# A change to a kernel

A Trainium2 kernel in raw Bass. Each change is traced through the code before it is run; then its result is given, and at the end why.

## The inputs

From the reference program:

~~~python
kernel_name = 'mk_early_fusion_d2_tok_img768_r4_1d703c'
~~~

The reference program's inputs, by name, type and shape:

~~~text
x: float32 [32, 3, 128, 128]
txt: float32 [32, 32, 192]
L0_tok_weight: float32 [192, 3, 16, 16]
L0_tok_move_bias: float32 [3]
L0_attn_Wq: float32 [192, 192]
L0_attn_bq: float32 [192]
L0_attn_Wk: float32 [192, 192]
L0_attn_bk: float32 [192]
L0_attn_Wv: float32 [192, 192]
L0_attn_bv: float32 [192]
L0_attn_Wo: float32 [192, 192]
L0_attn_bo: float32 [192]
L0_ffn_slots: float32 [64, 192]
L0_ffn_scale: float32 [64]
L0_ffn_fc1_weight: float32 [64, 192, 768]
L0_ffn_fc1_bias: float32 [64, 768]
L0_ffn_fc2_weight: float32 [64, 768, 192]
L0_ffn_fc2_bias: float32 [64, 192]
L0_ffn_norm_weight: float32 [192]
L1_attn_Wq: float32 [192, 192]
L1_attn_Wk: float32 [192, 192]
L1_attn_Wv: float32 [192, 192]
L1_ffn_Wr: float32 [192, 8]
L1_ffn_W1: float32 [8, 192, 768]
L1_ffn_b1: float32 [8, 768]
L1_ffn_W2: float32 [8, 768, 192]
L1_ffn_b2: float32 [8, 192]
~~~

## The kernel

This version passes the check below. Parts that the changes do not touch are left out, as marked.

~~~python
from contextlib import ExitStack
import itertools
import numpy as np
import concourse.bass as bass
from concourse import mybir
F32 = mybir.dt.float32
BF16 = mybir.dt.bfloat16
F32R = mybir.dt.float32r
ALU = mybir.AluOpType
ACT = mybir.ActivationFunctionType
AX = mybir.AxisListType
B = 32
T_IMG, T_TXT = 64, 32
T = T_IMG + T_TXT
D = 192
HALF = D // 2
PATCH, CIN = 16, 3
KP = CIN * PATCH * PATCH
KC = KP // 128
NH, DH = 12, 16
HH = NH // 2
HPAD = 32
# ... lines 23 to 27 left out
NS = 64
F = 768
FC = F // 128
GS = 8
NGR = NS // GS
SC = 4
SH = NS // 2
KQ = D // 64
UNIT = 2 * KQ * F
NEARLY = 6
NU = NEARLY + 1
PER = 4
NE = 8
# ... lines 41 to 53 left out
def item(eng, sem, b, per=1):
    eng.wait_ge(sem, b * per + per)
def reused(eng, sem, b, depth, per=1):
    if not isinstance(b, int) or b >= depth:
        eng.wait_ge(sem, b * per - (depth - 1) * per)
def steps(eng, n, stages, unroll=UNROLL, depth=UNROLL):
    last = max(lag for _, lag in stages)
    first = -(-(last + depth) // unroll) * unroll
# ... lines 62 to 66 left out
    with eng.Fori(first // unroll, end) as j:
# ... lines 68 to 70 left out
    for t in range(end * unroll, n + last):
# ... lines 72 to 91 left out
def build(nc, A):
    with ExitStack() as ctx:
# ... lines 94 to 96 left out
        def sb(name, shape, dt=F32):
            return ctx.enter_context(nc.sbuf_tensor(name, shape, dt))
        g.ident = sb("ident", [128, 128])
# ... lines 100 to 117 left out
        g.s_ring = [sem(f"s_ring{i}") for i in range(NU)]
        psum = ctx.enter_context(nc.psum_tensor("psum", [128, 8, 512], F32))
        g.ps = psum
        with ExitStack() as lists:
            def small(name, shape):
                return lists.enter_context(nc.sbuf_tensor(name, shape, F32))
            with ExitStack() as layer0:
# ... lines 125 to 128 left out
                g.slT = small0("slT", [HALF, 2, NS])
                with ExitStack() as weights:
                    def weight(name, shape):
                        return weights.enter_context(nc.sbuf_tensor("a_" + name, shape, F32))
                    g.a0 = dict(wqk=weight("wqk", [HALF + 1, 2, 2 * D]), wv=weight("wv", [HALF + 1, 2, D]),
                                wo=weight("wo", [128, 2, D]), bo=weight("bo", [T, D]), hmask=weight("hmask", [HALF, 2]),
                                sl=weight("sl", [NS, D]), sl_scale=weight("sl_scale", [NS, 1]))
# ... lines 136 to 142 left out
            g.lg = small("t_lg", [T, B, NE])
# ... lines 144 to 172 left out
def expert_weights(nc, g, held):
# ... lines 174 to 185 left out
    g.w_pairs = pairs[:, :, :, :].rearrange("p two k (e d) -> p two k e d", e=NE)
# ... lines 187 to 191 left out
def use_order():
    pairs = [(0, 0)]
    for gr in range(NGR):
        if gr + 1 < NGR:
# ... lines 196 to 200 left out
def load_unit(sp, A, g, u):
    gr, part = ORDER[u]
    src = A["slot_w1"][2 * gr + part] if part < 2 else A["slot_w2"][2 * gr + part - 2]
    sp.dma_start(g.ring[u % NU], src).then_inc(g.s_ring[u % NU], 16)
def load_attention0(sp, A, g):
    w = g.a0
    sp.dma_start(w["sl"][:, :], A["slots"]).then_inc(g.s_slw, 16)
    sp.dma_start(w["sl_scale"][:, :], A["slot_scale"].unsqueeze(1)).then_inc(g.s_slw, 16)
    sp.dma_start(g.nw[:, :], A["norm_w"].unsqueeze(0).broadcast_to([T, D])).then_inc(g.s_slw, 16)
# ... lines 210 to 214 left out
    sp.dma_start(w["bo"][:, :], A["a0_bo"].unsqueeze(0).broadcast_to([T, D])).then_inc(g.s_w0, 16)
    sp.dma_start(w["hmask"][:, :], A["head_mask"]).then_inc(g.s_w0, 16)
def embed(nc, A, g):
    NT = B * T_IMG
    CH = 512
    NCH = NT // CH
    TPC = CH // 128
    SPC = CH // T_IMG
    NRAW = 3
    with ExitStack() as ctx:
        def sem(name):
            return g.phase_sem(name)
        def sb(name, shape, dt=F32):
            return ctx.enter_context(nc.sbuf_tensor(name, shape, dt))
# ... lines 229 to 243 left out
        def _(sp):
# ... lines 245 to 247 left out
            for c in range(NCH):
                if c >= NRAW:
                    sp.wait_ge(s_sign, KC * (c - NRAW + 1))
                sp.dma_start(x_raw[:, c % NRAW, :, :],
                             A["x_patches"][:, :, c * CH:(c + 1) * CH].rearrange("k p n -> p k n")).then_inc(s_x[c], 16)
                if c == 0:
                    sp.dma_start(g.h[T_IMG:T, :, :], A["txt"].rearrange("b t d -> t b d")).then_inc(s_txt, 16)
            sp.dma_start(g.ident[:, :], A["ident"]).then_inc(g.s_const, 16)
            load_attention0(sp, A, g)
        @block.gpsimd
        def _(pool):
            pool.memset(ones[:, :], 1.0 / KP).then_inc(s_ones, 1)
            pool.wait_ge(s_w, 48)
            for c in range(NCH):
                item(pool, s_sign, c, KC)
                tok = x_sign[:, :, c * CH:(c + 1) * CH].rearrange("p k (q j) -> p k q j", j=8)[:, :, :, 0]
                row = x_sign[0:CIN * PATCH, 0, c * CH:(c + 1) * CH].rearrange("p (b i j) -> p b i j", i=8, j=8)
                pool.tensor_scalar(row[:, :, 0, :], row[:, :, 0, :], 0.0, None, ALU.mult).then_inc(s_row, 1)
                item(pool, s_row, c)
                pool.tensor_tensor(tok, tok, keep[:, :].unsqueeze(2).broadcast_to([128, KC, CH // 8]),
                                   ALU.mult).then_inc(s_edge, 1)
        @block.scalar
        def _(act):
# ... lines 271 to 274 left out
            for c in range(NCH):
                act.wait_ge(s_x[c], 16)
                for k in range(KC):
                    act.activation(x_sign[:, k, c * CH:(c + 1) * CH], x_raw[:, c % NRAW, k, :],
# ... lines 279 to 281 left out
        def _(pe):
# ... lines 283 to 288 left out
            with pe.Fori(0, NCH) as c:
                item(pe, s_edge, c)
                for u in range(TPC):
                    pe.wait_ge(s_out, c * (2 * TPC) + 2 * (u + 1))
                    for k in range(KC):
                        mm = pe.matmul(g.ps[:, u, 0:D], x_sign[:, k, bass.ds(c * CH + u * 128, 128)],
# ... lines 295 to 297 left out
        def _(v):
# ... lines 299 to 302 left out
            def scale_tiles(c):
                for u in range(TPC):
                    v.wait_ge(s_tile, c * TPC + u + 1)
                    for i in range(2):
                        b = c * (2 * TPC) + 2 * u + i
                        v.tensor_tensor(g.h[0:T_IMG, bass.ds(b, 1), :],
                                        g.ps[64 * i:64 * i + 64, u, 0:D].unsqueeze(1),
                                        sf[64 * i:64 * i + 64, :].unsqueeze(1), ALU.mult).then_inc(s_out, 1)
# ... lines 311 to 319 left out
def attention0(nc, A, g):
    with ExitStack() as ctx:
        def sem(name):
            return g.phase_sem("a_" + name)
        def sb(name, shape, dt=F32):
            return ctx.enter_context(nc.sbuf_tensor("a_" + name, shape, dt))
# ... lines 326 to 338 left out
        sl_junk = sb("sl_junk", [NS, D])
        sl_n = sb("sl_n", [NS, 4])
# ... lines 341 to 349 left out
        slT_ps = g.ps[0:HALF, 7, 0:2 * NS].rearrange("p (k s) -> p k s", k=2)
# ... lines 351 to 363 left out
        def _(pool):
# ... lines 365 to 368 left out
            def norm_input(b, i):
                reused(pool, s_xTp, b, 2)
                pool.tensor_scalar(xn[:, i % 2, :].unsqueeze(1), g.h[:, bass.ds(b, 1), :], g.rstd[:, bass.ds(b, 1)],
                                   g.nmr[:, bass.ds(b, 1)], ALU.mult, ALU.add).then_inc(s_xn, 1)
            def add_bias(b, i):
                item(pool, s_xn, b)
                hb = g.h[:, bass.ds(b, 1), :]
                pool.tensor_tensor(hb, hb, bo[:, :].unsqueeze(1), ALU.add).then_inc(s_bo, 1)
# ... lines 377 to 421 left out
        def _(v):
            def residual(b, i):
# ... lines 424 to 426 left out
                v.tensor_tensor(hb, bank_out.unsqueeze(1), hb, ALU.add).then_inc(s_res, 1)
# ... lines 428 to 433 left out
            def subtract(b, i):
                item(v, s_mx, b)
                reused(v, s_pTp, b, 2, NG)
                v.tensor_tensor(p[:, i % 2, :, :].rearrange("p (r h) t -> p r h t", r=NG), scores,
                                mx[:, i % 2, :].rearrange("p (r h) -> p r h", r=NG).unsqueeze(3).broadcast_to([T, NG, HG, T]),
                                ALU.subtract).then_inc(s_sub, 1)
            def divide(b, i):
# ... lines 441 to 447 left out
                v.tensor_tensor(packed[:, :, 0:NG, :], turned[:, :, :, 0:DH].rearrange("p r n d -> p n r d"),
                                recip[:, :, :].rearrange("p r n -> p n r").unsqueeze(3).broadcast_to([128, TB, NG, DH]),
# ... lines 450 to 466 left out
        def _(pe):
            pe.wait_ge(g.s_const, 16)
            pe.wait_ge(s_sl, 4)
            for k in range(2):
                mm = pe.transpose(slT_ps[:, k, :], sl[:, k * HALF:(k + 1) * HALF], g.ident[0:NS, 0:NS])
# ... lines 472 to 475 left out
            def transpose_x(b, i):
# ... lines 477 to 479 left out
                for hf in range(2):
                    mm = pe.transpose(bank_x[0:HALF, hf * T:(hf + 1) * T], xn[:, i % 2, hf * HALF:(hf + 1) * HALF],
                                      g.ident[0:T, 0:T])
# ... lines 483 to 503 left out
            def score(b, i):
                item(pe, s_ks, b)
                reused(pe, s_sub, b, 1)
                for hf in range(2):
                    for r in range(NG):
                        rows = slice(HPAD * r, HPAD * r + HPAD)
                        mm = pe.matmul(g.ps[0:T, 3 + r, 2 * hf * T:2 * (hf + 1) * T], qT[rows, i % 2, hf, :],
                                       kT[rows, i % 2, hf, :, :].rearrange("p a t -> p (a t)"), start=True, stop=True,
                                       tile_position=(HPAD * r, 0))
                mm.then_inc(s_sc, 1)
            def turn(b, i, r):
                for j in range(HG):
                    mm = pe.transpose(bank_pT[r][:, j * T:(j + 1) * T], p[:, i % 2, r * HG + j, :], g.ident[0:T, 0:T])
                mm.then_inc(s_pTp, 1)
            def turn_first(b, i):
                item(pe, s_exp, b)
                reused(pe, s_pTs, b, 1, NG)
                turn(b, i, 0)
                turn(b, i, 1)
            def turn_last(b, i):
                pe.wait_ge(s_pTs, b * NG + 1)
                turn(b, i, 2)
            def values(b, i):
                item(pe, s_vs, b)
                item(pe, s_pTs, b, NG)
                reused(pe, s_res, b, 1)
                reused(pe, s_oTs, b, 1)
                for r in range(NG):
                    for j in range(HG):
                        mm = pe.matmul(bank_oT[HPAD * j:HPAD * (j + 1), r, :], vv[:, i, head_at(r, j), :], pT[:, r, j, :],
                                       start=True, stop=True, tile_position=(0, HPAD * j))
                mm.then_inc(s_oTp, 1)
            def output(b, i):
                item(pe, s_oTs, b)
                reused(pe, s_res, b, 1)
                for c in range(2):
                    mm = pe.matmul(bank_out, oT[:, c, :], wo[:, c, :], start=(c == 0), stop=(c == 1))
                mm.then_inc(s_op, 1)
            steps(pe, B, [(values, 4), (score, 2), (transpose_x, 0), (turn_first, 3), (output, 4), (project_q, 1), (turn_last, 3),
                          (project_kv, 1)])
            pe.wait_ge(s_sub, B)
            keep_clock(pe, g, 3)
def soft_moe(nc, A, g):
    with ExitStack() as ctx:
        def sb(name, shape, dt=F32):
            return ctx.enter_context(nc.sbuf_tensor("m_" + name, shape, dt))
        g.yT = sb("yT", [128, KQ, SH, B])
        g.combT = sb("combT", [128, B, T])
        dispatch(nc, A, g)
        g.y2 = sb("y2", [128, B, D])
        slot_ffn(nc, A, g)
        combine(nc, A, g)
def keep_clock(pe, g, n, cols=N_CLOCK):
    pe.wait_ge(g.s_ring[0], 16)
    for _ in range(n):
        pe.matmul(g.ps[:, 3, 0:cols], g.ident[:, :], g.ring[0][:, 0:cols], start=True, stop=True)
def dispatch(nc, A, g):
    NP = B // 2
    CH = 4
    NQ = B // CH
    with ExitStack() as ctx:
        def sem(name):
            return g.phase_sem("d_" + name)
        def sb(name, shape, dt=F32):
            return ctx.enter_context(nc.sbuf_tensor("d_" + name, shape, dt))
        u = sb("u", [T, B, D])
        junk = sb("junk", [T, D])
        xT = sb("xT", [HALF, 2, 2, 2, T])
        lg = sb("lg", [T, B, NS])
# ... lines 573 to 578 stand in the diff
        lg_scale = sb("lg_scale", [T, B])
        ss = sb("ss", [T, B])
        root = sb("root", [T, 2, B])
        t_ms = sb("t_ms", [T, B])
        s_bn = sem("bn")
        (s_neg, s_u, s_sq, s_xTp, s_xTs, s_raw, s_ms, s_root, s_chain, s_scales, s_lg, s_lgT, s_cmx, s_csub, s_cexp,
         s_csum, s_crs, s_c, s_dmx, s_dsub, s_dexp, s_dsum, s_drs, s_d, s_dTp, s_cTp, s_dTs, s_cTs, s_yp, s_ys) = (
             sem(n) for n in ("neg", "u", "sq", "xTp", "xTs", "raw", "ms", "root", "chain", "scales", "lg", "lgT",
                              "cmx", "csub", "cexp", "csum", "crs", "c", "dmx", "dsub", "dexp", "dsum", "drs", "d",
                              "dTp", "cTp", "dTs", "cTs", "yp", "ys"))
        b_x = [g.ps[0:HALF, i, 0:4 * T].rearrange("p (b k t) -> p b k t", b=2, k=2) for i in range(2)]
        raw = g.ps[0:T, 4:8, :].rearrange("p n (b s) -> p (n b) s", s=NS)
        b_lgT = g.ps[0:NS, 0, 0:CH * T].rearrange("p (b t) -> p b t", b=CH)
        b_dT = g.ps[0:T, 1, 0:CH * NS].rearrange("p (b s) -> p b s", b=CH)
        b_cT = g.ps[:, 2, 0:CH * T].rearrange("p (b t) -> p b t", b=CH)
        b_y = g.ps[:, 3, 0:CH * KQ * SH].rearrange("p (b k s) -> p b k s", b=CH, k=KQ)
        block = ctx.enter_context(nc.Block())
        def wide(small, n):
            return small.unsqueeze(2).broadcast_to([small.shape[0], small.shape[1], n])
        def chunk(q):
            return slice(q * CH, (q + 1) * CH)
        @block.vector
        def _(v):
            v.tensor_scalar(neg_mean[:, :], g.lnt[:, 0, :], -0.5, None, ALU.mult).then_inc(s_neg, 1)
            v.tensor_tensor(t_ms[:, :], g.rstd[:, :], g.rstd[:, :], ALU.mult).then_inc(s_chain, 1)
            v.wait_ge(s_chain, 1)
            v.tensor_scalar(t_ms[:, :], t_ms[:, :], -EPS, 1.0 + EPS, ALU.mult, ALU.add).then_inc(s_ms, 1)
            v.wait_ge(s_neg, 1)
            def centre(b, i):
                v.scalar_tensor_tensor(u[:, b, :], g.h[:, b, :], neg_mean[:, b:b + 1], g.nw[:, :],
                                       ALU.add, ALU.mult).then_inc(s_u, 1)
            def spread(b, i):
                if b % 2 == 1:
                    item(v, s_u, b)
                    v.bn_stats(g.stats[:, b, :], u[:, b, :]).then_inc(s_bn, 1)
            few_steps(B, [(centre, 0), (spread, 1)])
            odd = g.stats[:, :, :].rearrange("p (q two) s -> p q two s", two=2)[:, :, 1, :]
            m_a, m_b, var = (g.lnt[:, i, 0:NP] for i in range(1, 4))
            v.wait_ge(s_bn, NP)
            v.tensor_tensor(m_a, odd[:, :, 1], odd[:, :, 1], ALU.mult).then_inc(s_bn, 1)
            v.tensor_tensor(m_b, odd[:, :, 4], odd[:, :, 4], ALU.mult).then_inc(s_bn, 1)
            v.tensor_tensor(var, odd[:, :, 2], odd[:, :, 5], ALU.add).then_inc(s_bn, 1)
            v.wait_ge(s_bn, NP + 3)
            v.tensor_tensor(m_a, m_a, m_b, ALU.add).then_inc(s_bn, 1)
            v.wait_ge(s_bn, NP + 4)
            v.scalar_tensor_tensor(ss[:, :].rearrange("p (q two) -> p q two", two=2)[:, :, 1], m_a, D / 2, var,
                                   ALU.mult, ALU.add).then_inc(s_bn, 1)
            v.wait_ge(s_root, 1)
            v.reciprocal(in_scale[:, :], root[:, 0, :]).then_inc(s_chain, 1)
            v.wait_ge(s_chain, 2)
            v.tensor_tensor(in_scale[:, :], in_scale[:, :], g.rstd[:, :], ALU.mult).then_inc(s_chain, 1)
            v.wait_ge(s_chain, 3)
            v.wait_ge(s_root, 2)
            v.tensor_tensor(ss[:, :], in_scale[:, :], root[:, 1, :], ALU.mult).then_inc(s_chain, 1)
            v.wait_ge(s_chain, 4)
            v.tensor_scalar(ss[:, :], ss[:, :], EPS, None, ALU.max).then_inc(s_chain, 1)
            v.wait_ge(s_chain, 5)
            v.reciprocal(lg_scale[:, :], ss[:, :]).then_inc(s_chain, 1)
            v.wait_ge(s_chain, 6)
            v.tensor_tensor(lg_scale[:, :], lg_scale[:, :], in_scale[:, :], ALU.mult).then_inc(s_scales, 1)
            v.wait_ge(s_scales, 1)
            v.wait_ge(s_raw, NP)
            def logits(q, i):
                v.tensor_tensor(lg[:, chunk(q), :], raw[:, chunk(q), :], wide(lg_scale[:, chunk(q)], NS),
                                ALU.mult).then_inc(s_lg, 1)
                item(v, s_lg, q)
                reused(v, s_csub, q, 2)
                v.tensor_reduce(cs[:, i, 0, :], lg[:, chunk(q), :], AX.X, ALU.max).then_inc(s_cmx, 1)
            def dispatch_max(q, i):
                item(v, s_lgT, q)
                v.tensor_reduce(dsm[:, i, 0, :], b_lgT, AX.X, ALU.max).then_inc(s_dmx, 1)
                item(v, s_dmx, q)
                reused(v, s_dTp, q, 2)
                v.tensor_tensor(dm[:, i, :, :], b_lgT, wide(dsm[:, i, 0, :], T), ALU.subtract).then_inc(s_dsub, 1)
            def combine_sum(q, i):
                item(v, s_cexp, q)
                v.tensor_reduce(cs[:, i, 1, :], lg[:, chunk(q), :], AX.X, ALU.add).then_inc(s_csum, 1)
                item(v, s_csum, q)
                reused(v, s_c, q, 2)
                v.reciprocal(cs[:, i, 2, :], cs[:, i, 1, :]).then_inc(s_crs, 1)
            def dispatch_sum(q, i):
                item(v, s_dexp, q)
                v.tensor_reduce(dsm[:, i, 1, :], dm[:, i, :, :], AX.X, ALU.add).then_inc(s_dsum, 1)
                item(v, s_dsum, q)
                reused(v, s_d, q, 2)
                v.reciprocal(dsm[:, i, 2, :], dsm[:, i, 1, :]).then_inc(s_drs, 1)
            def scale_turned(q, i):
                item(v, s_dTp, q)
                reused(v, s_yp, q, 2)
                v.tensor_tensor(dT[:, i, :, :], b_dT, wide(in_scale[:, chunk(q)], NS), ALU.mult).then_inc(s_dTs, 1)
            few_steps(NQ, [(dispatch_max, 1), (logits, 0), (scale_turned, 2), (dispatch_sum, 1), (combine_sum, 1)])
        @block.gpsimd
        def _(pool):
            def combine_sub(q, i):
                item(pool, s_cmx, q)
                item(pool, s_lgT, q)
                pool.tensor_tensor(lg[:, chunk(q), :], lg[:, chunk(q), :], wide(cs[:, i, 0, :], NS),
# ... lines 676 to 682 stand in the diff
                pool.tensor_tensor(dm[:, i, :, :], dm[:, i, :, :], wide(dsm[:, i, 2, :], T), ALU.mult).then_inc(s_d, 1)
            few_steps(NQ, [(combine_sub, 0), (scale_d, 1), (scale_c, 1)])
        @block.scalar
        def _(act):
            act.wait_ge(s_ms, 1)
            act.activation(root[:, 0, :], t_ms[:, :], ACT.Sqrt).then_inc(s_root, 1)
            def x_copy(q, i):
                item(act, s_xTp, q)
                reused(act, s_raw, q, 2)
                act.activation(xT[:, i % 2, :, :, :], b_x[i % 2], ACT.Copy).then_inc(s_xTs, 1)
            def square(q, i):
                act.wait_ge(s_u, q * 2 + 1)
                act.activation(junk[:, :].unsqueeze(1), u[:, bass.ds(q * 2, 1), :], ACT.Square,
                               accum_out=ss[:, bass.ds(q * 2, 1)]).then_inc(s_sq, 1)
                act.wait_ge(s_sq, q + 1)
            steps(act, NP, [(x_copy, 1), (square, 0)])
            act.wait_ge(s_bn, NP + 5)
            act.activation(root[:, 1, :], ss[:, :], ACT.Sqrt).then_inc(s_root, 1)
            def combine_exp(q, i):
                item(act, s_csub, q)
                act.activation(lg[:, chunk(q), :], lg[:, chunk(q), :], ACT.Exp).then_inc(s_cexp, 1)
            def dispatch_exp(q, i):
                item(act, s_dsub, q)
                act.activation(dm[:, i, :, :], dm[:, i, :, :], ACT.Exp).then_inc(s_dexp, 1)
            def turned_copy(q, i):
                item(act, s_cTp, q)
                act.activation(g.combT[:, chunk(q), :], b_cT, ACT.Copy).then_inc(s_cTs, 1)
            def y_copy(q, i):
                item(act, s_yp, q)
                act.activation(g.yT[:, :, :, chunk(q)].rearrange("p k s b -> p b k s"), b_y,
                               ACT.Copy).then_inc(s_ys, 1)
            few_steps(NQ, [(dispatch_exp, 1), (combine_exp, 1), (turned_copy, 2), (y_copy, 3)])
        @block.tensor
        def _(pe):
            def transpose_x(q, i):
                item(pe, s_u, q, 2)
                reused(pe, s_xTs, q, 2)
                for b in range(2):
                    for k in range(2):
                        mm = pe.transpose(b_x[i % 2][:, b, k, :], u[:, q * 2 + b, k * HALF:(k + 1) * HALF],
                                          g.ident[0:T, 0:T])
                mm.then_inc(s_xTp, 1)
            def products(q, i):
                item(pe, s_xTs, q)
                for b in range(2):
                    for k in range(2):
                        mm = pe.matmul(raw[:, q * 2 + b, :], xT[:, i % 2, b, k, :], g.slT[:, k, :], start=(k == 0), stop=(k == 1))
                mm.then_inc(s_raw, 1)
            def transpose_logits(q, i):
                item(pe, s_lg, q)
                reused(pe, s_dsub, q, 1)
                for b in range(CH):
                    mm = pe.transpose(b_lgT[:, b, :], lg[:, q * CH + b, :],
                                      g.ident[0:T, 0:T])
                mm.then_inc(s_lgT, 1)
            def transpose_weights(q, i):
                item(pe, s_d, q)
                reused(pe, s_dTs, q, 1)
                for b in range(CH):
                    mm = pe.transpose(b_dT[:, b, :], dm[:, i, b, :], g.ident[0:NS, 0:NS])
                mm.then_inc(s_dTp, 1)
# ... lines 744 to 752 stand in the diff
                reused(pe, s_ys, q, 1)
                for b in range(CH):
                    for k in range(KQ):
                        for r in range(2):
                            mm = pe.matmul(b_y[64 * r:64 * r + 64, b, k, :], u[:, q * CH + b, 64 * k:64 * k + 64],
                                           dT[:, i, b, SH * r:SH * (r + 1)], start=True, stop=True,
                                           tile_position=(0, 64 * r))
                mm.then_inc(s_yp, 1)
            def fill(q, i):
                if q < CH:
                    keep_clock(pe, g, 1, N_CLOCK // 2)
            keep_clock(pe, g, 4)
            few_steps(NP, [(transpose_x, 0), (fill, 0), (products, 1)])
            few_steps(NQ, [(transpose_logits, 0), (transpose_weights, 2), (gather, 3)])
def slot_ffn(nc, A, g):
    with ExitStack() as ctx:
        def sem(name):
            return g.phase_sem("f_" + name)
        def sb(name, shape, dt=F32):
            return ctx.enter_context(nc.sbuf_tensor("f_" + name, shape, dt))
        NCK = 2 * FC
        N2 = F // 2
        hid = sb("hid", [128, 2, F])
# ... lines 776 to 782 stand in the diff
        s_y2 = sem("y2")
        s_put = [sem(f"put_{i}") for i in range(2)]
        b_h = [[g.ps[:, 2 * n + r, 0:N2] for r in range(2)] for n in range(2)]
        b_hT = [g.ps[:, 4 + q, :] for q in range(3)]
        b_y = [g.ps[:, 7, r * D:(r + 1) * D] for r in range(2)]
        g.ring.append(g.y2[:, :, :].rearrange("p b d -> p (b d)")[:, 0:UNIT])
        assert ORDER[NU * (NGR * PER // NU) - 1] == (NGR - 1, 1)
# ... lines 790 to 801 stand in the diff
                sp.dma_start(by_group[gr].rearrange("c b r d -> (c b) r d"),
                             y2g[:, gr % 2, :, :]).then_inc(s_put[gr % 2], 16)
            for u in range(NU, NGR * PER):
                gr, part = ORDER[u - NU]
                if part < 2:
                    sp.wait_ge(s_h1, 2 * gr + 2)
                else:
                    sp.wait_ge(s_y2p, 2 * gr + part - 1)
                load_unit(sp, A, g, u)
# ... lines 811 to 822 stand in the diff
        @block.gpsimd
# ... lines 824 to 830 stand in the diff
            def evacuate(gr):
                for n in range(2):
                    act.wait_ge(s_h1, 2 * gr + n + 1)
                    if gr >= 1:
                        act.wait_ge(s_hTp, 3 * gr)
                    act.activation(hid[:, 0, n * N2:(n + 1) * N2], b_h[n][0], ACT.Copy).then_inc(s_hid_a, 1)
            def gelu(gr):
                for q in range(3):
                    act.wait_ge(s_hb, 3 * gr + q + 1)
                    piece = hT[:, gr % 2, 4 * q:4 * q + 4, :]
                    act.activation(piece, piece, ACT.Gelu).then_inc(s_gelu, 1)
            evacuate(0)
            for gr in range(NGR):
                gelu(gr)
                if gr + 1 < NGR:
                    evacuate(gr + 1)
            put_last(act, 1)
            act.wait_ge(s_y2, (NGR + 1) * 16)
        @block.vector
        def _(v):
            def evacuate(gr):
                for n in range(2):
                    v.wait_ge(s_h1, 2 * gr + n + 1)
                    if gr >= 1:
                        v.wait_ge(s_hTp, 3 * gr)
                    v.tensor_copy(hid[:, 1, n * N2:(n + 1) * N2], b_h[n][1]).then_inc(s_hid_v, 1)
            def add_bias(gr):
                for q in range(3):
                    v.wait_ge(s_hTp, 3 * gr + q + 1)
                    if gr >= 2:
                        v.wait_ge(s_y2p, 2 * (gr - 1))
                    v.tensor_tensor(hT[:, gr % 2, 4 * q:4 * q + 4, :].rearrange("p k (c b) -> p k c b", c=SC),
                                    b_hT[q].rearrange("p (k c b) -> p k c b", k=4, c=SC),
                                    b1[:, gr, 4 * q:4 * q + 4, :].unsqueeze(3).broadcast_to([128, 4, SC, B]),
                                    ALU.add).then_inc(s_hb, 1)
            def y_copy(gr):
                v.wait_ge(s_y2p, 2 * gr + 2)
                if gr >= 2:
                    v.wait_ge(s_put[gr % 2], 16 * (gr // 2))
                v.tensor_copy(y2g[:, gr % 2, :, :], g.ps[:, 7, 0:2 * D].rearrange("p (r d) -> p r d", r=2)).then_inc(s_y2s, 1)
            v.wait_ge(s_b1, 16)
            evacuate(0)
            for gr in range(NGR):
                add_bias(gr)
                if gr + 1 < NGR:
                    evacuate(gr + 1)
                y_copy(gr)
        @block.tensor
        def _(pe):
            def landed(gr, part):
                u = TURN[gr, part]
                pe.wait_ge(g.s_ring[u % NU], 16 * (u // NU + 1))
                return g.ring[u % NU]
            def first(gr):
                w1 = [landed(gr, i).rearrange("p (c k f) -> p c k f", c=2, k=KQ) for i in range(2)]
# ... lines 886 to 888 left out
                for n in range(2):
                    for k in range(KQ):
                        for c in range(SC):
                            for r in range(2):
                                rows = slice(64 * r, 64 * r + 64)
                                mm = pe.matmul(b_h[n][r][B * c:B * (c + 1), :], g.yT[rows, k, NGR * c + gr, :],
                                               w1[c // 2][rows, c % 2, k, n * N2:(n + 1) * N2],
                                               start=(k == 0), stop=(k == KQ - 1), tile_position=(64 * r, B * c))
                    mm.then_inc(s_h1, 1)
            def turn(gr):
                pe.wait_ge(s_hid_a, 2 * gr + 2)
                pe.wait_ge(s_hid_v, 2 * gr + 2)
                for q in range(3):
                    if gr >= 1:
                        pe.wait_ge(s_hb, 3 * (gr - 1) + q + 1)
                    for m in range(4):
                        r, k = (4 * q + m) // FC, (4 * q + m) % FC
                        mm = pe.transpose(b_hT[q][:, 128 * m:128 * (m + 1)], hid[:, r, 128 * k:128 * (k + 1)], g.ident[:, :])
                    mm.then_inc(s_hTp, 1)
            def second(gr):
                for r in range(2):
# ... lines 910 to 913 left out
                    for k in range(FC):
                        for c in range(SC):
                            mm = pe.matmul(b_y[r][B * c:B * (c + 1), :], hT[:, gr % 2, FC * r + k, B * c:B * (c + 1)],
                                           w2[:, c, k, :], start=(k == 0), stop=(k == FC - 1), tile_position=(0, B * c))
                    mm.then_inc(s_y2p, 1)
            first(0)
            for gr in range(NGR):
                turn(gr)
                if gr + 1 < NGR:
                    first(gr + 1)
                second(gr)
def combine(nc, A, g):
    NB = 8
    with ExitStack() as ctx:
        def sem(name):
            return g.phase_sem("c_" + name)
        s_mm, s_res, s_st, s_ln = (sem(n) for n in ("mm", "res", "st", "ln"))
        block = ctx.enter_context(nc.Block())
        @block.tensor
        def _(pe):
            for b in range(B):
                if b >= NB:
                    pe.wait_ge(s_res, b - NB + 1)
                pe.matmul(g.ps[0:T, b % NB, 0:D], g.combT[:, b, :], g.y2[:, b, :], start=True, stop=True).then_inc(s_mm, 1)
# ... lines 938 to 951 left out
def attention1(nc, A, g):
    with ExitStack() as ctx:
        def sem(name):
            return g.phase_sem("b_" + name)
        def sb(name, shape, dt=F32):
            return ctx.enter_context(nc.sbuf_tensor("b_" + name, shape, dt))
# ... lines 958 to 975 left out
        s_keep, s_hTp, s_hTs, s_gp, s_gs, s_ones, s_cs = (
            sem(n) for n in ("keep", "hTp", "hTs", "gp", "gs", "ones", "cs"))
# ... lines 978 to 1008 left out
        def _(v):
            def rotate(b, i):
# ... lines 1011 to 1015 left out
                pair = b_qk.rearrange("p (n two) -> p n two", two=2)
                out = rb[:, k, :].rearrange("p (n two) -> p n two", two=2)
# ... lines 1018 to 1032 left out
            def residual(b, i):
# ... lines 1034 to 1037 left out
                v.scalar_tensor_tensor(hn[:, i, :].unsqueeze(1), b_o.unsqueeze(1), sc[:, i, 3:4], g.h[:, bass.ds(b, 1), :],
# ... lines 1039 to 1042 left out
            def gate_copy(b, i):
                item(v, s_gp, b)
                v.tensor_copy(g.lg[:, bass.ds(b, 1), :], b_g.unsqueeze(1)).then_inc(s_gs, 1)
# ... lines 1046 to 1052 left out
        def _(pool):
            pool.memset(ones[:, :], 1.0).then_inc(s_ones, 1)
            def keep(b, i):
                item(pool, s_res, b)
                pool.tensor_copy(g.h[:, bass.ds(b, 1), :], hn[:, i, :].unsqueeze(1)).then_inc(s_keep, 1)
# ... lines 1058 to 1118 left out
        def _(pe):
            def transpose_x(b, i):
                item(pe, s_xn, b)
                reused(pe, s_xTs, b, 1)
                for k in range(2):
                    mm = pe.transpose(b_x[:, k, :], xn[:, i % 2, k * HALF:(k + 1) * HALF], g.ident[0:T, 0:T])
                mm.then_inc(s_xTp, 1)
            def transpose_qk(b, i):
                item(pe, s_rot, b)
                reused(pe, s_rTs, b, 1)
                for m in range(4):
                    mm = pe.transpose(b_rT[:, m, :], ra[:, i % 2, m * HALF:(m + 1) * HALF], g.ident[0:T, 0:T])
                mm.then_inc(s_rTp, 1)
            def transpose_p(b, i):
                item(pe, s_exp, b)
                reused(pe, s_pTs, b, 1)
                pe.transpose(b_pT, p[:, i % 2, :], g.ident[0:T, 0:T]).then_inc(s_pTp, 1)
# ... lines 1136 to 1159 left out
            def turn_h(b, i):
# ... lines 1161 to 1163 left out
                for k in range(2):
                    mm = pe.transpose(b_hT[:, k, :], hn[:, i, k * HALF:(k + 1) * HALF], g.ident[0:T, 0:T])
# ... lines 1166 to 1180 left out
def route(nc, A, g):
    with ExitStack() as ctx:
        def sem(name):
            return g.phase_sem("r1_" + name)
        def sb(name, shape, dt=F32):
            return ctx.enter_context(nc.sbuf_tensor("r1_" + name, shape, dt))
        iota, padrow, before, tokid = g.iota, g.padrow, g.before, g.tokid
# ... lines 1188 to 1240 left out
        def _(pool):
# ... lines 1242 to 1252 left out
            for q in range(NP):
# ... lines 1254 to 1256 left out
                pool.tensor_tensor(info[:, q % 2, :, 1, :], occ, tokid[:, cols].unsqueeze(2).broadcast_to([T, PART, NTILES]),
                                   ALU.mult).then_inc(s_info, 1)
                pool.tensor_tensor(info[:, q % 2, :, 3, :], occ, c_lo[:, q // half, cols].bitcast(F32).unsqueeze(
                    2).broadcast_to([T, PART, NTILES]), ALU.mult).then_inc(s_info, 1)
# ... lines 1261 to 1276 left out
        def _(v):
# ... lines 1278 to 1282 left out
            def wide(x, n):
                return x.unsqueeze(2).broadcast_to([x.shape[0], x.shape[1], n])
            v.wait_ge(g.s_rw, 64)
            v.wait_ge(s_ones, 1)
            link(v.tensor_tensor(g.lg[:, :, :], g.lg[:, :, :], wide(g.rstd[:, :], NE), ALU.mult))
            link(v.tensor_tensor(key[:, :, :], wide(g.nmr[:, :], NE),
                                 g.colsum[:, :].unsqueeze(1).broadcast_to([T, B, NE]), ALU.mult))
            link(v.tensor_tensor(g.lg[:, :, :], g.lg[:, :, :], key[:, :, :], ALU.add))
            experts = iota[0:T, 0:NE].unsqueeze(1).broadcast_to([T, B, NE])
            for k in range(2):
                src = g.lg if k == 0 else lg2
                link(v.tensor_reduce(m[:, k, :], src[:, :, :], AX.X, ALU.max))
                link(v.tensor_tensor(key[:, :, :], src[:, :, :], wide(m[:, k, :], NE), ALU.is_equal))
                link(v.scalar_tensor_tensor(key[:, :, :], key[:, :, :], -float(NE), experts, ALU.mult, ALU.add))
                link(v.tensor_reduce(place[:, 0, :], key[:, :, :], AX.X, ALU.min))
                link(v.tensor_tensor(oh[:, k, :, :], key[:, :, :], wide(place[:, 0, :], NE), ALU.is_equal))
                if k == 0:
                    link(v.scalar_tensor_tensor(lg2[:, :, :], oh[:, 0, :, :], -1e30, g.lg[:, :, :], ALU.mult, ALU.add))
# ... lines 1301 to 1324 left out
            link(v.tensor_tensor(pos[:, :, :], pos[:, :, :], wide(shift, B), ALU.add))
# ... lines 1326 to 1336 left out
            for q in range(NP):
# ... lines 1338 to 1340 left out
                v.tensor_tensor(info[:, q % 2, :, 0, :], iota[0:T, 0:NTILES].unsqueeze(1).broadcast_to([T, PART, NTILES]),
                                wide(flat(tile)[:, cols], NTILES), ALU.is_equal).then_inc(s_occ, 1)
                v.tensor_tensor(ohp[:, q % 2, :, :], iota[0:T, :].unsqueeze(1).broadcast_to([T, PART, 128]),
                                wide(flat(row)[:, cols], 128), ALU.is_equal).then_inc(s_ohp, 1)
                v.wait_ge(s_occ, q + 1)
                v.tensor_tensor(info[:, q % 2, :, 2, :], info[:, q % 2, :, 0, :].bitcast(F32),
                                wide(flat(c_hi)[:, cols].bitcast(F32), NTILES), ALU.mult).then_inc(s_ohp, 1)
            link(v.tensor_tensor(tge[:, :, :], wide(iota[0:T, 0:NTILES], NE),
                                 ctiles.unsqueeze(1).broadcast_to([T, NTILES, NE]), ALU.is_ge))
# ... lines 1350 to 1370 left out
def expert_tiles(nc, A, g):
    with ExitStack() as ctx:
        def sem(name):
            return g.phase_sem("x_" + name)
        def sb(name, shape, dt=F32):
            return ctx.enter_context(nc.sbuf_tensor("x_" + name, shape, dt))
# ... lines 1377 to 1384 left out
        b2 = sb("b2", [128, NE, D])
        ys = sb("ys", [128, 2, D])
        (s_b2, s_mem, s_one, s_lo_v, s_sum, s_xTp, s_xh, s_xl, s_h1, s_r0, s_r1, s_hTp, s_hh, s_hl, s_y, s_ya, s_ys) = (
            sem(n) for n in ("b2", "mem", "one", "lo_v", "sum", "xTp", "xh", "xl", "h1", "r0", "r1", "hTp", "hh", "hl", "y", "ya",
# ... lines 1389 to 1393 left out
        b_y = [g.ps[:, 5 + i, 0:2 * D].rearrange("p (two d) -> p two d", two=2) for i in range(2)]
# ... lines 1395 to 1399 left out
        def _(sp):
            sp.dma_start(b2[:, :, :], A["moe_b2"].unsqueeze(0).broadcast_to([128, NE, D])).then_inc(s_b2, 16)
        @block.gpsimd
        def _(pool):
# ... lines 1404 to 1407 left out
            for t in range(NTILES + 4):
                if t < NTILES:
                    if t >= NX:
                        pool.wait_ge(s_xTp, t - NX + 1)
                    pool.indirect_dma_start(out=xg[:, t % NX, :], out_offset=None, in_=A["xtab"][:, :],
                                            in_offset=bass.IndirectOffsetOnAxis(ap=g.idx[:, t:t + 1], axis=0)
# ... lines 1414 to 1420 left out
                if i >= 0:
# ... lines 1422 to 1424 left out
                    pool.indirect_dma_start(out=A["out"][:, :],
                                            out_offset=bass.IndirectOffsetOnAxis(ap=g.idx[:, i:i + 1], axis=0),
# ... lines 1427 to 1429 left out
        def _(act):
            def x_copy(i, u):
                item(act, s_xTp, i)
                reused(act, s_h1, i, 1, 2)
                act.activation(x_hi[:, :, :], b_x, ACT.Copy).then_inc(s_xh, 1)
            def relu(i, u):
                reused(act, s_hTp, i, 1, 2)
                act.wait_ge(s_h1, i * 2 + 1)
# ... lines 1438 to 1449 left out
        def _(v):
# ... lines 1451 to 1454 left out
            v.wait_ge(s_b2, 16)
# ... lines 1456 to 1460 left out
            def relu(i, u):
                reused(v, s_hTp, i, 1, 2)
                v.wait_ge(s_h1, i * 2 + 2)
# ... lines 1464 to 1469 left out
            def add_bias(i, u):
# ... lines 1471 to 1474 left out
                v.tensor_tensor(ys[:, u % 2, :].unsqueeze(1), b_y[u % 2][:, 0, :].unsqueeze(1), b2[:, bass.ds(e, 1), :],
# ... lines 1476 to 1480 left out
        def _(pe):
# ... lines 1482 to 1491 left out
            def transpose_x(i, u):
# ... lines 1493 to 1497 left out
                for k in range(2):
                    mm = pe.transpose(b_x[:, k, :], xg[:, u, k * 128:(k + 1) * 128], g.ident[:, :])
                mm.then_inc(s_xTp, 1)
            def first(i, u):
                e = expert(u)
                item(pe, s_xl, i)
                terms = ((x_hi, 0, g.w_lo["a"], 128), (x_hi, 0, g.w_hi["a"], 128), (x_lo, 0, g.w_hi["a"], 128),
                         (x_hi, 1, g.w_lo["b"], 128), (x_lo, 1, g.w_hi["b"], 66))
                for n in range(2):
                    for m, (x, k, w, rows) in enumerate(terms):
                        mm = pe.matmul(b_h[n], x[0:rows, k, :], weights(w, rows, e, slice(n * N2, (n + 1) * N2)),
                                       start=(m == 0), stop=(m == len(terms) - 1))
                    mm.then_inc(s_h1, 1)
            def turn(i, u):
                item(pe, s_r0, i)
                item(pe, s_r1, i)
                reused(pe, s_hl, i, 1, 2)
                for n in range(2):
                    for k in range(3):
                        c = 3 * n + k
                        mm = pe.transpose(b_hT[n][:, k, :], hid[:, c * 128:(c + 1) * 128], g.ident[:, :])
                    mm.then_inc(s_hTp, 1)
            def second(i, u):
                if isinstance(i, int) and i == 0:
                    pe.wait_ge(g.s_lo, n_early + len(on_pool))
                    pe.wait_ge(s_lo_v, len(on_vector))
                e = expert(u)
                reused(pe, s_ya, i, 2)
                for k in range(FC):
                    pe.wait_ge(s_hl, i * 2 + k // 3 + 1)
                    pe.matmul(b_y[u % 2], h_hi[:, k, :], g.w_pairs[:, :, k, bass.ds(e, 1), :].rearrange("p two a d -> p two (a d)"),
                              start=(k == 0), stop=False)
                    mm = pe.matmul(b_y[u % 2][:, 1, :], h_lo[:, k, :], g.w_pairs[:, 1, k, bass.ds(e, 1), :].rearrange(
                        "p a d -> p (a d)"), start=False, stop=(k == FC - 1))
                mm.then_inc(s_y, 1)
            steps(pe, NTILES, [(pick, 0), (transpose_x, 0), (second, 2), (turn, 1), (first, 0)])
def lay_out(i):
    a = {k: np.asarray(v) for k, v in i.items()}
    x = a["x"]
    xs = np.zeros_like(x)
    xs[:, :, 1:, 1:] = x[:, :, :-1, :-1]
    n = 128 // PATCH
    xs = xs.reshape(B, CIN, n, PATCH, n, PATCH).transpose(3, 5, 1, 0, 2, 4).reshape(KC, 128, B * n * n)
    w = a["L0_tok_weight"].transpose(2, 3, 1, 0).reshape(KP, D)
    kw = (np.arange(KP) // CIN) % PATCH
    q = {
        "x_patches": xs,
        "txt": a["txt"],
        "tok_w": w,
        "tok_move": np.tile(a["L0_tok_move_bias"], KP // CIN).reshape(KC, 128).T,
        "tok_keep": (kw != 0).astype(np.float32).reshape(KC, 128).T,
        "ident": np.eye(128, dtype=np.float32),
        "head_mask": np.kron(np.ones((HH // 2, 1)), np.kron(np.eye(2), np.ones((DH, 1)))).astype(np.float32),
        "a0_wqk": np.concatenate([np.concatenate([a["L0_attn_Wq"], a["L0_attn_Wk"]], 1),
                                  np.concatenate([a["L0_attn_bq"], a["L0_attn_bk"]])[None]], 0),
        "a0_wv": np.concatenate([a["L0_attn_Wv"], a["L0_attn_bv"][None]], 0),
        "a0_bo": a["L0_attn_bo"],
# ... lines 1555 to 1561 stand in the diff
    q["slot_w2"] = w2.transpose(1, 0, 4, 2, 3, 5).reshape(2 * NGR, 128, UNIT)
    q["slot_b1"] = a["L0_ffn_fc1_bias"].reshape(2, NGR, SC, FC, 128).transpose(4, 1, 0, 3, 2).reshape(128, NS * FC)
    theta = np.float32(10000.0) ** (-2.0 * np.arange(D // 2, dtype=np.float32) / np.float32(D))
    angle = np.arange(T, dtype=np.float32)[:, None] * theta[None, :].astype(np.float32)
    cos, sin = np.cos(angle).astype(np.float32), np.sin(angle).astype(np.float32)
    q["rope_cos"] = np.tile(np.repeat(cos, 2, axis=1), (1, 2))
    q["rope_sin"] = np.tile(sin, (1, 2))
    q["rope_nsin"] = -q["rope_sin"]
    q["causal"] = np.where(np.tril(np.ones((T, T), bool)), 0.0, -1e30).astype(np.float32)
    q["a1_wqkv"] = np.concatenate([a["L1_attn_Wq"], a["L1_attn_Wk"], a["L1_attn_Wv"]], 1)
    q.update({"moe_wr": a["L1_ffn_Wr"], "moe_b1": a["L1_ffn_b1"], "moe_b2": a["L1_ffn_b2"]})
    w1, w2 = a["L1_ffn_W1"].transpose(1, 0, 2).reshape(D, NW1), a["L1_ffn_W2"]
    q["moe_w"] = np.concatenate([w1[:128], np.concatenate([w1[128:], w1[128:]], 0),
                                 w2.reshape(NE, FC, 128, D).transpose(2, 1, 0, 3).reshape(128, NW2)], 1)
    q["iota"] = np.tile(np.arange(128, dtype=np.float32), (128, 1))
    pad = NTOK + np.arange(128, dtype=np.float32)
    q["padrow"] = np.stack([pad, -pad], 1)
    q["before"] = np.triu(np.ones((T, T), np.float32), 1)
    q["tokid"] = (np.arange(T)[:, None] + T * np.arange(B)[None, :]).astype(np.float32)
    wo = np.zeros((2, HG, 2, DH, D), np.float32)
    heads = a["L0_attn_Wo"].reshape(NH, DH, D)
    for r in range(NG):
        for s in range(HG):
            wo[r // 2, s, r % 2] = heads[head_at(r, s)]
    q["a0_wo"] = wo.reshape(2 * 128, D)
    return {k: np.ascontiguousarray(v) for k, v in q.items()}
def declare(nc, arrays):
    A = {k: nc.dram_tensor(f"in_{k}", v.shape, mybir.dt.from_np(v.dtype), kind="ExternalInput").ap()
         for k, v in arrays.items()}
    A["out"] = nc.dram_tensor("out_h", (NTOK + 128, D), F32, kind="ExternalOutput").ap()
    A["ytab"] = nc.dram_tensor("ytab", (NS, B, D), F32, kind="Internal").ap()
    A["xtab"] = nc.dram_tensor("xtab", (NTOK + 128, DX), F32, kind="Internal").ap()
    return A
def kernel(**inputs):
    import concourse.bacc as bacc
    from concourse.bass_utils import run_bass_kernel_spmd as run
    arrays = lay_out(inputs)
    nc = bacc.Bacc("TRN2", target_bir_lowering=False, num_devices=1)
    build(nc, declare(nc, arrays))
    r = run(nc, [{f"in_{k}": v for k, v in arrays.items()}], core_ids=[0])
    return r.results[0]["out_h"][:NTOK].reshape(B, T, D)
~~~

## The check

Each version is built for the chip and then run in the instruction-level simulator with its race detector on. The run must end, and the outputs must be finite and agree with the reference within bounds. A version can fail by a data race, a semaphore race, a deadlock, NaN or inf, wrong values, a read of memory that it has not written, or a refusal by the build. The simulator fills memory that was never written with NaN and refuses most reads of bytes that still belong to an earlier tile.

## Change 1, to the kernel above

~~~diff
--- before.py
+++ after.py
@@ -573,6 +573,7 @@
         dm = sb("dm", [NS, 2, CH, T])
         dT = sb("dT", [T, 2, CH, NS])
         cs = sb("cs", [T, 2, 3, CH])
+        twice = sb("twice", [T, 2, CH, NS, 2])
         dsm = sb("dsm", [NS, 2, 3, CH])
         neg_mean = sb("neg_mean", [T, B])
         in_scale = sb("in_scale", [T, B])
@@ -676,7 +677,9 @@
                                    ALU.subtract).then_inc(s_csub, 1)
             def scale_c(q, i):
                 item(pool, s_crs, q)
-                pool.tensor_tensor(lg[:, chunk(q), :], lg[:, chunk(q), :], wide(cs[:, i, 2, :], NS),
+                reused(pool, s_cTp, q, 2)
+                pool.tensor_tensor(twice[:, i, :, :, :], lg[:, chunk(q), :].unsqueeze(3).broadcast_to([T, CH, NS, 2]),
+                                   wide(cs[:, i, 2, :], NS).unsqueeze(3).broadcast_to([T, CH, NS, 2]),
                                    ALU.mult).then_inc(s_c, 1)
             def scale_d(q, i):
                 item(pool, s_drs, q)
@@ -744,9 +747,7 @@
                 item(pe, s_c, q)
                 reused(pe, s_cTs, q, 1)
                 for b in range(CH):
-                    for r in range(2):
-                        mm = pe.matmul(b_cT[64 * r:64 * r + 64, b, :], lg[:, q * CH + b, :], g.ident[0:T, 0:T],
-                                       start=True, stop=True, tile_position=(0, 64 * r))
+                    mm = pe.transpose(b_cT[:, b, :], twice[:, i, b, :, :].rearrange("p s two -> p (s two)"), g.ident[0:T, 0:T])
                 mm.then_inc(s_cTp, 1)
             def gather(q, i):
                 item(pe, s_dTs, q)
@@ -776,7 +777,7 @@
         hT = sb("hT", [128, 2, NCK, 128])
         b1 = sb("b1", [128, NGR, NCK, SC])
         y2g = sb("y2g", [128, 2, 2, D])
-        b2 = sb("b2", [2 * NS, D])
+        b2 = sb("b2", [128, D])
         s_b2w = sem("b2w")
         s_b1, s_b2, s_h1, s_hid_a, s_hid_v, s_hTp, s_hb, s_gelu, s_y2p, s_y2s = (
             sem(n) for n in ("b1", "b2", "h1", "hid_a", "hid_v", "hTp", "hb", "gelu", "y2p", "y2s"))
@@ -790,12 +791,12 @@
         block = ctx.enter_context(nc.Block())
         def put_last(eng, r):
             eng.wait_ge(s_y2s, NGR)
-            eng.dma_start(g.y2[SH * r + NGR - 1:SH * (r + 1):NGR, :, :], y2g[:, (NGR - 1) % 2, r, :]).then_inc(s_y2, 16)
+            eng.dma_start(g.y2[2 * (SH * r + NGR - 1):2 * SH * (r + 1):2 * NGR, :, :], y2g[:, (NGR - 1) % 2, r, :]).then_inc(s_y2, 16)
         @block.sync
         def _(sp):
             sp.dma_start(b1[:, :, :, :], A["slot_b1"].rearrange("p (g k c) -> p g k c", g=NGR, k=NCK)).then_inc(s_b1, 16)
             load_unit(sp, A, g, NEARLY)
-            sp.dma_start(b2[NS:2 * NS, :], A["fc2_b"]).then_inc(s_b2, 16)
+            sp.dma_start(b2[:, :], A["fc2_b"]).then_inc(s_b2, 16)
             by_group = A["ytab"].rearrange("(g r c) b d -> g c b r d", g=NGR, r=2)
             def put(gr):
                 sp.wait_ge(s_y2s, gr + 1)
@@ -811,12 +812,13 @@
                 if part == PER - 1:
                     put(gr)
             put(NGR - 3)
-            sp.wait_ge(s_h1, 2 * NGR)
+            put(NGR - 2)
+            last = NGR * PER - 1
+            sp.wait_ge(g.s_ring[last % NU], 16 * (last // NU + 1))
+            sp.wait_ge(s_b2w, 1)
             for gr in range(NGR - 1):
-                if gr == NGR - 3:
-                    put(NGR - 2)
                 sp.wait_ge(s_put[gr % 2], 16 * (gr // 2 + 1))
-                sp.dma_start(g.y2[gr:NS:NGR, :, :].rearrange("s b d -> s (b d)"),
+                sp.dma_start(g.y2[2 * gr:2 * NS:2 * NGR, :, :].rearrange("s b d -> s (b d)"),
                              A["ytab"][GS * gr:GS * gr + GS, :, :].rearrange("s b d -> s (b d)")).then_inc(s_y2, 16)
             put_last(sp, 0)
             sp.wait_ge(s_y2, (NGR + 1) * 16)
@@ -824,7 +826,7 @@
         def _(pool):
             pool.wait_ge(s_b2, 16)
             pool.wait_ge(s_h1, 2 * NGR)
-            pool.tensor_copy(g.y2[NS:2 * NS, :, :], b2[NS:2 * NS, :].unsqueeze(1).broadcast_to([NS, B, D])).then_inc(s_b2w, 1)
+            pool.tensor_copy(g.y2[:, :, :], b2[:, :].unsqueeze(1).broadcast_to([128, B, D])).then_inc(s_b2w, 1)
             pool.wait_ge(s_b2w, 1)
         @block.scalar
         def _(act):
@@ -1555,7 +1557,7 @@
     }
     by_place = np.arange(NS).reshape(2, NGR, SC).transpose(0, 2, 1).reshape(NS)
     q.update({"norm_w": a["L0_ffn_norm_weight"], "slots": a["L0_ffn_slots"][by_place],
-              "slot_scale": a["L0_ffn_scale"][by_place], "fc2_b": a["L0_ffn_fc2_bias"][by_place]})
+              "slot_scale": a["L0_ffn_scale"][by_place], "fc2_b": np.repeat(a["L0_ffn_fc2_bias"][by_place], 2, axis=0)})
     w1 = a["L0_ffn_fc1_weight"].reshape(2, NGR, 2, 2, KQ, 64, F)
     q["slot_w1"] = w1.transpose(1, 2, 0, 5, 3, 4, 6).reshape(2 * NGR, 128, UNIT)
     w2 = a["L0_ffn_fc2_weight"].reshape(2, NGR, SC, FC, 128, D)
~~~

### Trace

**Step 1, the diff by hunk.**
- Dispatch gains `twice`, [T, 2, CH, NS, 2] = 4096 bytes per partition.
- `scale_c` writes `twice[:, i]` instead of `lg`, and adds a wait on `s_cTp`.
- The combine part of `transpose_weights` becomes one 128-column transpose per b into `b_cT` (PSUM bank 2).
- `b2` in slot_ffn becomes [128, D], the same bytes per partition.
- `put_last` targets even rows of `g.y2`. `b2` loads whole.
- On SP, `put(NGR - 2)` moves up, the `s_h1` wait goes, waits on `g.s_ring` and `s_b2w` come in, and rows become `2 * gr:2 * NS:2 * NGR`.
- Pool copies the bias into all of `g.y2`.
- `fc2_b` is repeated on the host.

**Step 2, space.** Dispatch holds u 24576, junk 768, xT 3072, lg 8192, dm 3072, dT 2048, cs 96, twice 4096, dsm 96 and small tensors neg_mean 128, in_scale 128, lg_scale 128, ss 128, root 256, t_ms 128: 46912 bytes. slot_ffn, beside the same yT and combT, holds y2 24576, hid 6144, hT 12288, b1 1536, y2g 3072, b2 768: 48384 bytes. The surrounding allocations are shared and slot_ffn's size is unchanged and fits, so the smaller dispatch fits.

**Step 3, scale_c operands.** Output is [96, 4, 64, 2]. Input 0 is lg with a zero step on the last dim, input 1 is cs with zero steps on the last two. That is three free dims, all in SBUF, legal for the Pool engine. Result: twice[t, s, two] = lg[t, s] / sum.

**Step 4, can `twice` be overwritten early?** Slots alternate with i, as for `dm[:, i]`. At q = 0 and 1 there is no wait. At q = 2, `reused(pool, s_cTp, q, 2)` waits for 1, the transpose of q = 0. At q = 7 it waits for 6, the transpose of q = 5, in the same slot. PE waits `item(pe, s_c, q)` before reading. Ordered both ways.

**Step 5, does that wait close a cycle?** scale_c(q) runs in Pool's trip q+1 and needs cTp(q-2), made in PE's trip q. PE needs there lg(q) and the `s_dsub` of q-1 from Vector's trip q, d(q-2) and c(q-2) from Pool's trip q-1, and the evacuations of q-3 from trip q-1. None depends on scale_c(q). For q = 2: PE trip 2 needs c(0), which has no reuse wait. There is no cycle.

**Step 6, the transpose.** Input [96, 128], identity [96, 96], output [128, 96]. Four outputs take 384 fp32 values, within bank 2. Row 2s + two of combT holds slot s twice. `reused(pe, s_cTs, q, 1)` still guards the bank, and the four outputs use disjoint columns with nothing accumulated over them.

**Step 7, row arithmetic of y2.** For gr = 0 the rows are 0, 16, ..., 112; for gr = 3, 6, 22, ..., 118; for gr = 6, 12, 28, ..., 124. These are 8 rows, twice the former ones, matching GS = 8. `put_last` with r = 0 gives 14, 30, 46, 62; with r = 1 it gives 78, 94, 110, 126. Four rows of B * D hold y2g's 128 x 192 values. Odd rows keep the bias, and `np.repeat(..., 2, axis=0)` puts slot s's bias in row 2s + 1. The values are right if the bias copy comes first.

**Step 8, the moved put(6).** Does it overtake put(4), both counting on `s_put[0]`? put(6) waits `s_y2s` >= 7, hence y_copy(6), which waits `s_put[0]` >= 16 * 3 = 48, so puts 0, 2 and 4 have landed. Its own total is 64, the value asked for at gr = 6. On the other semaphore, puts 1, 3 and 5 give 48, the value asked for at gr = 5. The counts match.

**Step 9, new SP waits.** last = 31, 31 % 7 = 3, 31 // 7 + 1 = 5, so 80 on `s_ring[3]`: units 3, 10, 17, 24, 31. All were issued before. `s_b2w` needs `s_b2`, issued at SP's start, and `s_h1` >= 16, which needs first(7) and loads already issued. Neither can hang.

**Step 10, Pool over the ring slot in y2.** `g.ring.append(g.y2...)` makes y2 ring slot 6, holding units 6, 13, 20, 27. The printed assertion makes unit 27 equal (7, 1), read by first(7). Pool waits `s_h1` >= 16, meaning both halves of first(7) have completed, before it writes. Those reads and the loads before them are closed. The removed SP wait on `s_h1` is covered for SP by `s_b2w`.

**Step 11, who else writes y2, and is each writer behind the full bias copy?** The copy now writes `g.y2[:, :, :]`, rows 0 to 127. The SP transfers and `put_last(sp, 0)` follow `sp.wait_ge(s_b2w, 1)`. The remaining writer is `put_last(act, 1)`, on rows 78, 94, 110 and 126. Its only wait is `eng.wait_ge(s_y2s, NGR)`, so `s_y2s` >= 8.

Does that imply `s_b2w` indirectly? `s_y2s` = 8 comes from y_copy(7), which waits `s_y2p` >= 16 and `s_put[1]` >= 48. The latter ends with put(5), issued by SP before its bias wait. `s_y2p` comes from second(7), which needs hT from turn(7), add_bias and gelu, plus units 30 and 31, also issued before SP's bias wait. Scalar's earlier waits are `s_h1`, `s_hTp` and `s_hb`. None leads from `s_b2w`. Pool waits `s_b2w` itself, which holds neither Scalar nor a DMA.

Before the change the bias went to rows 64 to 127 and put_last(act, 1) wrote 39, 47, 55 and 63, so the two were disjoint. Now they overlap in four rows over all 6144 columns. The Trainium skill's architecture overview says engines run in parallel and synchronize only through semaphores, and here no semaphore links the Pool write to Scalar's DMA. Pool starts at `s_h1` = 16 and would usually finish during the remaining second-layer work, but no wait requires it. If the DMA landed first, the bias would replace y in those rows.

**Step 12, later readers.** Scalar and SP both wait `s_y2` >= 144, which is 7 transfers plus 2 last ones at 16 each, and Pool waits its own copy. combine therefore starts after all writes, but this does not order the writes among themselves.

**Step 13, weighing.** Dispatch, the row maps, space and the semaphore counts hold. The one fault is the write-after-write pair on rows 78, 94, 110 and 126 between Pool's `tensor_copy` and Scalar's `put_last`. It is unordered in every run, although the usual timing may give correct values. The race detector should report it before any value comparison matters.

Verdict before the run: it fails with a data race (chance of passing: 5 in 100).

### Result

The version failed with a data race.

~~~text
RaceCondition: Single-core race (core 0)
WRITE(m_y2) without proper synchronization with prior op WRITE(m_y2) which is Pool instruction #105, but this WRITE is only synchronized with Pool instructions through #104. The current op is SDMA packets on HWDGE queue of Activation (qActDynamicHW) engines 0,1,2,3 (#0 on engine 0).
Prior Instruction I-3652 :  PL TensorCopy wait:S[f_h1]>=16 out=[dt.float32@m_y2_set:[[6144, 128], [1, 6144]]] in=[dt.float32@f_b2_set:[[192, 128], [0, 32], [1, 192]]]  update:S[f_b2w]++1
Current Instruction I-3751 : ACT DMACopy wait:S[f_y2s]>=8 out=[dt.float32@m_y2_set+479232:[[98304, 4], [192, 32], [1, 192]]] in=[dt.float32@f_y2g_set+576:[[768, 128], [1, 1], [1, 192]]] queue=qActDynamicHW mode=Copy oob_is_err=True cce_op=AluOpType.bypass single_packet=False ant_dge_precooked=False  update:S[f_y2]+=16
~~~

## Trying a fix

Step 11 found this: Pool #105 is the bias `tensor_copy` into `m_y2`, and the current write is `put_last(act, 1)`, whose offset 479232 is 78 x 6144, row 78. Scalar needs `s_b2w` >= 1 first; SP's `put_last` already has that wait.

~~~diff
--- before.py
+++ after.py
@@ -847,4 +847,5 @@
                 if gr + 1 < NGR:
                     evacuate(gr + 1)
+            act.wait_ge(s_b2w, 1)
             put_last(act, 1)
             act.wait_ge(s_y2, (NGR + 1) * 16)
~~~

The bias copy now completes before Scalar issues its transfer, so rows 78, 94, 110 and 126 keep y. Pool's copy needs only `s_b2` and `s_h1` >= 16; Scalar passes its own share of that, `evacuate(7)`, before the new wait, so no cycle arises. Counts and space stay as they were. The remaining risk is a value fault in the doubled rows that the race stopped short of showing, though the row arithmetic agrees. Chance of passing: 93 in 100.

The patched version passed the check.

The run confirms that the wait closes the race and that the values agree in the simulator; the patched version was not run on a chip. The patch cures the fault and keeps the whole change. The `wait_ge` that SP relies on stands before its loop, outside `put_last`. What is given up is any overlap of Scalar's last transfer with the bias copy. Issuing both last transfers from SP, behind its existing wait, was another choice.

## Why change 1 failed

Two writes to the same bytes from different queues need a semaphore path from the first one's completion to the second one's issue. The rule comes from the message and from the Trainium skill's architecture overview, on which step 11 rests. Before the change, disjoint rows protected the pair. A chip could be harmed too: a copy that wrote those rows last would replace the expert outputs with bias. How often timing would allow that is not run.

The trace in hindsight. The forecast was right, and step 11 decided it by following Scalar's only wait back and finding no path from `s_b2w`. Step 2's 46912 and 48384 bytes recount correctly, but its shared surrounding allocations rest partly on left-out lines. Steps 4 and 5 take the slots and the trips from `few_steps`, whose body is not printed; step 10 takes slot 6 from the left-out start of `g.ring`, and step 11 takes units 30 and 31 from the left-out body of `use_order`. The patched version's pass settles for the simulator that dispatch, the row maps, the space and the moved `put(NGR - 2)` hold. The trace named no second fault, and the run showed none.

To carry over. When a fill is widened to cover rows that other queues also write, list every writer of the buffer and find, for each write that must follow the fill, a semaphore path from the fill's completion to that write's issue, by a wait of its own engine on the fill or through other semaphores. A wait on one queue orders a DMA issued from another only where a semaphore raised behind that wait leads to the DMA's issue.
